# A change to a kernel

A Trainium2 kernel in raw Bass. Each change is traced through the code before it is run; then its result is given, and at the end why.

## The inputs

The reference program's inputs, by name, type and shape:

~~~text
L0_attn_inputs_embeds: float32 [8, 256, 128]
L0_attn_Wqkv: float32 [12, 384, 128]
L0_attn_bqkv: float32 [12, 384]
L0_attn_Wproj: float32 [12, 128, 128]
L0_attn_bproj: float32 [12, 128]
L0_ffn_q_w: float32 [128, 128]
L0_ffn_k_w: float32 [128, 128]
L0_ffn_v_w: float32 [128, 128]
L0_ffn_out_w: float32 [128, 128]
L0_ffn_gate_w: float32 [128, 128]
L0_ffn_gate_b: float32 [128]
L0_ffn_scale_w: float32 [16, 8]
L0_ffn_n1_g: float32 [128]
L0_ffn_n1_b: float32 [128]
L0_ffn_n2_g: float32 [128]
L0_ffn_n2_b: float32 [128]
L0_ffn_moe_gate_w: float32 [128, 8]
L0_ffn_moe_gate_b: float32 [8]
L0_ffn_w1: float32 [8, 128, 256]
L0_ffn_b1: float32 [8, 256]
L0_ffn_ln_g: float32 [8, 256]
L0_ffn_ln_b: float32 [8, 256]
L0_ffn_w2: float32 [8, 256, 128]
L0_ffn_b2: float32 [8, 128]
L0_ffn_res_scale: float32 [8]
~~~

## The kernel

This version passes the check below. Parts that the changes do not touch are left out, as marked.

~~~python
import numpy as np
import concourse.bass as bass
from concourse import mybir
from concourse.alu_op_type import AluOpType as ALU
from contextlib import ExitStack
fp32 = mybir.dt.float32
bf16 = mybir.dt.bfloat16
u32 = mybir.dt.uint32
ACT = mybir.ActivationFunctionType
AX = mybir.AxisListType
P = 128
B, T, C = 8, 256, 128
TT = T // P
NT = B * TT
L = 12
H = 16
HD = C // H
E, F = 8, 256
FC = F // P
GB = 4
Q4 = 4
QW = P // Q4
EPS = 1e-5
SCALE = float(np.float32(1.0) / np.sqrt(np.float32(HD)))
NS = (NT * P + (E - 1) * (P - 1)) // P
NX = NS + 2
NSLOT = 3
CBQ, CBP, CKT, CVT, CQT, CPT, CQN = 0, 1, 2, 2 + C, 2 + 2 * C, 2 + 3 * C, 2 + 4 * C
CQB = CQN + C
WCOLS = CQB
BQ = C + B
def build(nc, x_d, lw_d, lb_d, fw, consts, out_d):
    ctx = ExitStack()
    with ctx:
        def sb(name, shape, dt=fp32):
            return ctx.enter_context(nc.sbuf_tensor(name, shape, dt))
        def sem(name):
            return ctx.enter_context(nc.semaphore(name))
        X = sb("X", [P, B, TT, C])
        XT = sb("XT", [P, B, T])
        IR = sb("IR", [P, B, C])
        BR = sb("BR", [B, 2, 2 * C])
        KV = sb("KV", [P, 2 * C])
        MEAN = sb("MEAN", [P, B])
        MEAN0 = sb("MEAN0", [P, B])
        MSUM = sb("MSUM", [P, B])
        IDN = sb("IDN", [P, P])
        MASK = sb("MASK", [P, Q4, QW])
        DIAG = sb("DIAG", [B, B])
        AVG = sb("AVG", [P, P])
        arena = sb("ARENA", [P, 10752])
        at = [0]
        def piece(n, *dims):
            v = arena[:, at[0]:at[0] + n]
            at[0] += n
            names = "abcd"[:len(dims)]
            return v.rearrange(f"p ({' '.join(names)}) -> p {' '.join(names)}", **dict(zip(names, dims)))
        G = piece(B * C, B, C)
        RT = piece(B * C, B, C)
        IA = piece(2 * B * C, 2, B, C)
        U = piece(B * C, B, C)
        GV = piece(B * C, B, C)
        MF = piece(B * C, B, C)
        BT = piece(B * BQ, B, BQ)
        V8 = piece(B * C, B, C)
        WL = piece(2 * (WCOLS + B), 2, WCOLS + B)
        at[0] = 0
        HT = piece(NT * P, NT, P)
        QF = piece(NT * P, NT, P)
        QP = piece(3 * NT * P // 2, 3 * NT * P // 2).bitcast(bf16).rearrange("p (s t) -> p s t", s=3)
        KP = piece(3 * NT * P // 2, 3 * NT * P // 2).bitcast(bf16).rearrange("p (s t) -> p s t", s=3)
        KF = HT
        ON = HT
        OTS = sb("OTS", [P, 3, Q4, T])
        VT = sb("VT", [P, NT + TT, H, HD])
        VS = sb("VS", [P, NSLOT, TT, H, QW])
        PT = sb("PT", [P, 4, 2, T])
        STK = sb("STK", [P, 2, NSLOT, H, T], bf16)
        QS, KS = STK[:, 0], STK[:, 1]
        TH = sb("TH", [P, NT, P])
        X2 = sb("X2", [P, NT, C])
        NM = sb("NM", [P, NSLOT, H, TT])
        SHF = sb("SHF", [TT * H // 2, 2, P])
        SH = sb("SH", [TT * H // 2, 2, 3, P], bf16)
        RC = sb("RC", [P, 2, H])
        QW_ = {n: sb(n, [P, C]) for n in ("qw", "kw", "vw", "ow", "gw")}
        SWB = sb("SWB", [P, P])
        SWC = sb("SWC", [P, 1])
        GBH = sb("GBH", [P, 2])
        EM = sb("EM", [P, P])
        ROWS = sb("ROWS", [P, 4, C])
        MG = sb("MG", [P, E])
        ER = sb("ER", [P, 3, E])
        NH = sb("NH", [P, NT])
        ST = sb("ST", [P, NT, 6])
        MV = sb("MV", [P, NT, 2])
        VE = sb("VE", [P, NT])
        RS = sb("RS", [P, NT])
        OT = QF
        late = STK[:].rearrange("p a b c d -> p (a b c d)").bitcast(fp32)
        la = [0]
        def late_piece(n):
            la[0] += n
            return late[:, la[0] - n:la[0]]
        X2T = late_piece(NT * P)
        ACC = late_piece(NT * C).rearrange("p (n c) -> p n c", n=NT)
        XS = late_piece(4 * C).rearrange("p (u k c) -> p u k c", u=2, k=2)
        YS = late_piece(4 * C).rearrange("p (u k c) -> p u k c", u=2, k=2)
        XST = late_piece(4 * P).rearrange("p (u t) -> p u t", u=2)
        HN = late_piece(4 * F).rearrange("p (u k f) -> p u k f", u=2, k=2)
        GT = late_piece(4 * F).rearrange("p (u c t) -> p u c t", u=2, c=FC)
        W1 = sb("W1", [P, E, F])
        W2 = sb("W2", [P, E, FC, C])
        LNW = sb("LNW", [P, 2, FC, E])
# ... lines 115 to 119 left out
        ALF = sb("ALF", [3, 2])
# ... lines 121 to 124 left out
        NB = sb("NB", [P, NT])
        vals = VT[:].rearrange("p n h d -> p (n h d)")
        va = [0]
        def value_piece(n, a, b):
            va[0] += n
            return vals[:, va[0] - n:va[0]].rearrange("p (a b) -> p a b", a=a)
        RT8 = [value_piece(NT * E, NT, E) for n in range(3)]
        OH = value_piece((NT + 1) * E, NT + 1, E)
        BASE = value_piece(NT * E, NT, E)
        UNIT = value_piece(P * 2, 2, P)
        SC_ = value_piece(E * NT + E * E + NX, 1, E * NT + E * E + NX)[:, 0]
        FULL = value_piece(E * NT, E, NT)
        BEFORE = value_piece(E * E, E, E)
        LATER = value_piece(NX * (E - 2), NX, E - 2)
        TILES = SC_[:, 0:E * NT].rearrange("p (e k) -> p e k", e=E)
        LOWER = SC_[:, E * NT:E * NT + E * E].rearrange("p (e d) -> p e d", e=E)
        TILE = SC_[:, E * NT + E * E:]
        NTILE, START = sb("NTILE", [P, E]), sb("START", [P, E])
        SLOT, TEXP = sb("SLOT", [P, NT]), sb("TEXP", [P, NX])
        SLOTI = sb("SLOTI", [P, NT], u32)
        TEXPI = sb("TEXPI", [P, NX], u32)
        R1 = [sb(f"R1_{n}", [P, NT]) for n in range(6)]
        RSC = sb("RSC", [P, NT])
        WS = sb("WS", [P, NT])
        SW = sb("SW", [P, NT])
        PS = ctx.enter_context(nc.psum_tensor("PS", [P, 8, 512], fp32))
        scr = nc.dram_tensor("parts", (2, H, 3, HD, (NT + TT) * P), bf16).ap()
        xs_d = nc.dram_tensor("sorted_x2", (NS * P, C), fp32).ap()
        ys_d = nc.dram_tensor("sorted_outputs", (NS * P, C), fp32).ap()
        scm = nc.dram_tensor("shifts", (NSLOT, 3, H, T), bf16).ap()
        def bank(g, k):
            return PS[:, 4 * g + k, :]
        def batches(ap):
            return ap.rearrange("p (b c) -> p b c", b=GB)
# ... lines 159 to 161 left out
        s_zero = sem("pool_constants_set")
# ... lines 163 to 172 left out
        s_row = sem("mean_keys_values_done")
        s_kv = sem("mean_keys_values_copied")
        s_v8 = sem("mean_values_spread")
        s_qbd = sem("mean_queries_done")
        s_qb = sem("mean_queries_ready")
        s_k = sem("ktv_done")
        s_m = sem("ktv_masked")
        s_r = sem("rt_done")
        s_rt = sem("rt_ready")
# ... lines 182 to 191 left out
        s_stk0 = sem("stack_constants_set")
# ... lines 193 to 203 left out
        s_xtc = sem("x1t_copied")
        s_q = sem("queries_done")
        s_qf = sem("queries_copied")
        s_kd = sem("keys_done")
        s_kf = sem("keys_scaled")
        s_z = sem("query_scale_done")
        s_th = sem("query_scale_tanh")
        s_v = sem("values_done")
        s_vt = sem("values_copied")
        s_qs = sem("queries_scaled")
        s_swb = sem("scale_weights_spread")
        s_q1, s_q1r, s_q2, s_q3 = (sem(f"query_{n}") for n in ("part_1", "rest_1", "part_2", "part_3"))
        s_k1, s_k1r, s_k2, s_k3 = (sem(f"key_{n}") for n in ("part_1", "rest_1", "part_2", "part_3"))
        s_scr = sem("parts_stored")
# ... lines 218 to 255 left out
        s_zf = sem("sorted_rows_cleared")
# ... lines 257 to 283 left out
        NPAIR = NS // 2
        assert NS % 2 == 0 and NPAIR % 2 == 1
        def tile_experts(engine, first, n):
            return nc.values_load_multi_w_load_instructions(
                TEXPI[0:1, bass.ds(first, n)], engines=(engine,), min_val=0, max_val=E - 2,
                skip_runtime_bounds_check_because="it counts E - 2 comparisons")[1]
        def alone(engine, semaphore, value):
            engine.wait_ge(semaphore, value)
            engine.nop(nofuse=True)
        XN = X[:].rearrange("p b t c -> p (b t) c")
        cols = lambda i: slice(4 * P * i, 4 * P * (i + 1))
        flat = lambda ap: ap.rearrange("p a c -> p (a c)")
        XTF = XT[:].rearrange("p b t -> p (b t)")
        SROW = 3 * QW
        KEXP, KMAX = SROW + 3, 2 * QW + HD
        @block.sync
        def _(sp):
# ... lines 301 to 303 left out
            sp.dma_start(IDN[:], consts["ident"]).then_inc(s_const, 16)
            sp.dma_start(MASK[:], consts["mask"]).then_inc(s_const, 16)
            sp.dma_start(DIAG[:], consts["diag"]).then_inc(s_const, 16)
            sp.dma_start(B1F, fw["b1"].broadcast_to([3, E * F])).then_inc(s_eb, 16)
            sp.dma_start(ALF[:], consts["alf"]).then_inc(s_eb, 16)
            sp.dma_start(B2F, fw["b2"].broadcast_to([3, E * C])).then_inc(s_ebp, 16)
            for u in range(2):
                sp.dma_start(WL[:, u, 0:WCOLS], lw_d[u]).then_inc(s_w[u], 16)
                sp.dma_start(BR[:, u, :], lb_d[u:u + 1, :].broadcast_to([B, 2 * C])).then_inc(s_w[u], 16)
            sp.wait_ge(s_vsz, 1)
            sp.dma_start(xs_d.rearrange("(p n) c -> p (n c)", p=P), VS[:].rearrange("p a b c d -> p (a b c d)")[:, 0:NS * C]).then_inc(s_zf, 16)
            with sp.Fori(0, L // 2 - 1) as i:
                for u in range(2):
                    sp.wait_ge(s_mean, 2 * i + u + 2)
                    sp.dma_start(WL[:, u, 0:WCOLS], lw_d[bass.ds(2 * i + u + 2, 1)].rearrange("l p c -> p (l c)")).then_inc(s_w[u], 16)
                    sp.dma_start(BR[:, u, :], lb_d[bass.ds(2 * i + u + 2, 1), :].broadcast_to([B, 2 * C])).then_inc(s_w[u], 16)
            for n, w in QW_.items():
                sp.dma_start(w[:], fw[n]).then_inc(s_wf, 16)
            sp.dma_start(SWC[:], fw["swc"]).then_inc(s_wf, 16)
            sp.dma_start(EM[:], consts["em"]).then_inc(s_wf, 16)
            sp.dma_start(GBH[:, 0:1], fw["gb"]).then_inc(s_we, 16)
            sp.dma_start(ROWS[:], fw["rows"].broadcast_to([P, 4 * C]).rearrange("p (r c) -> p r c", r=4)).then_inc(s_we, 16)
            sp.dma_start(ER[:], fw["er"].broadcast_to([P, 3 * E]).rearrange("p (r c) -> p r c", r=3)).then_inc(s_we, 16)
            sp.dma_start(MG[:], fw["mg"]).then_inc(s_we, 16)
            sp.dma_start(W1[:], fw["w1"]).then_inc(s_we, 16)
            sp.dma_start(W2[:], fw["w2"]).then_inc(s_we, 16)
            sp.dma_start(LNW[:], fw["lnw"]).then_inc(s_we, 16)
            for i in range(4):
                sp.wait_ge(s_q3, i + 1)
                sp.wait_ge(s_k3, i + 1)
                for n, part in enumerate((QP, KP)):
                    for s in range(3):
                        sp.dma_start(scr[n, :, s, :, cols(i)], part[:, s, cols(i)]).then_inc(s_scr, 16)
            for n, part in enumerate((QP, KP)):
                for s in range(3):
                    sp.dma_start(scr[n, :, s, :, B * T:], part[:, s, (B - 1) * T:]).then_inc(s_scr, 16)
            def load_stack(n, slot):
                tok = bass.ds(n * T, T)
                q = scr[0, :, :, :, tok].rearrange("h s d t -> s d h t")
                k = scr[1, :, :, :, tok].rearrange("h s d t -> (s d) h t")
                row = 0
                for part, times in ((0, 3), (1, 2), (2, 1)):
                    for _ in range(times):
                        sp.dma_start(QS[HD * row:HD * (row + 1), slot], q[part]).then_inc(s_stk[slot], 16)
                        row += 1
                row = 0
                for parts in (3, 2, 1):
                    sp.dma_start(KS[HD * row:HD * (row + parts), slot], k[0:HD * parts]).then_inc(s_stk[slot], 16)
                    row += parts
            def load_shift(n, slot, half):
                heads = slice(half * H // 2, (half + 1) * H // 2)
                sp.wait_ge(s_shd, 2 * n + half + 1)
                sp.dma_start(scm[slot, :, heads, :].rearrange("s h (q t) -> (h q) s t", q=TT), SH[:, half]).then_inc(s_shs[half], 16)
                sp.wait_ge(s_shs[half], 16 * (n + 1))
                sp.dma_start(QS[SROW:SROW + 3, slot, heads, :], scm[slot, :, heads, :]).then_inc(s_shl[half], 16)
            sp.wait_ge(s_scr, 16 * 30)
            sp.wait_ge(s_stk0, 3)
            for n in range(NSLOT):
                load_stack(n, n)
            for half in range(2):
                load_shift(0, 0, half)
            def sp_step(i, c, last):
                b = NSLOT * i + c
                if not last and c > 0:
                    sp.wait_ge(s_qk, 16 * b)
                    load_stack(b + 2, (c + 2) % NSLOT)
                if not last:
                    for half in range(2):
                        load_shift(b + 1, (c + 1) % NSLOT, half)
            sp_step(0, 0, False)
            with sp.Fori(0, 2) as i:
                for u in range(3):
                    sp_step(i, 1 + u, False)
            sp.wait_ge(s_vs, NSLOT + 6)
            sp.dma_start(UNIT, consts["unit"].rearrange("p (a b) -> p a b", a=2)).then_inc(s_sc, 16)
            sp.dma_start(SC_, consts["slots"].broadcast_to([P, E * NT + E * E + NX])).then_inc(s_sc, 16)
            sp.wait_ge(s_sct, 16 * NT)
            def load_sorted(m, u):
                if not isinstance(m, int) or m > 1:
                    sp.wait_ge(s_xst, m + 1 - 2)
                sp.dma_start(XS[:, u], xs_d[bass.ds(2 * m * P, 2 * P)].rearrange("(k p) c -> p k c", k=2)).then_inc(s_xs[u], 16)
            def store_outputs(m, u):
                sp.wait_ge(s_yc, m + 1)
                sp.dma_start(ys_d[bass.ds(2 * m * P, 2 * P)].rearrange("(k p) c -> p k c", k=2), YS[:, u]).then_inc(s_ys[u], 16)
# ... lines 388 to 403 left out
        def _(pool):
            nc.gpsimd.memset(B2P[:], 0.0).then_inc(s_ebp, 1)
            nc.gpsimd.memset(VS[:], 0.0).then_inc(s_vsz, 1)
            nc.gpsimd.memset(KV[:], 0.0).then_inc(s_zero, 1)
            nc.gpsimd.memset(V8[:], 0.0).then_inc(s_zero, 1)
            pool.wait_ge(s_const, 64)
            nc.gpsimd.tensor_copy(RT[:], IDN[:].unsqueeze(1).broadcast_to([P, B, C])).then_inc(s_zero, 1)
            nc.gpsimd.tensor_copy(IA[:, 1], IDN[:].unsqueeze(1).broadcast_to([P, B, C])).then_inc(s_zero, 1)
            with pool.Fori(0, L) as l:
                pool.wait_ge(s_kv, l + 1)
                nc.gpsimd.tensor_tensor(V8[0:B], KV[0:B, C:].unsqueeze(1).broadcast_to([B, B, C]),
                                        DIAG[:].unsqueeze(2).broadcast_to([B, B, C]), ALU.mult).then_inc(s_v8, 1)
            nc.gpsimd.memset(NH[:], -0.5).then_inc(s_stk0, 1)
            nc.gpsimd.memset(VT[:, NT:], 0.0).then_inc(s_stk0, 1)
            pool.wait_ge(s_zf, 16)
            nc.gpsimd.memset(VS[:, :, :, :, HD:HD + 1], 1.0).then_inc(s_zero, 1)
            pool.wait_ge(s_zero, 6)
            nc.gpsimd.memset(STK[:].bitcast(u32), 0).then_inc(s_zero, 1)
            pool.wait_ge(s_zero, 7)
            nc.gpsimd.memset(KS[SROW:SROW + 3], 1.0).then_inc(s_stk0, 1)
            pool.wait_ge(s_stk0, 3)
            def rstd(i):
                t = slice(4 * i, 4 * i + 4)
                pool.wait_ge(s_mv, i + 1)
                nc.gpsimd.tensor_scalar(VE[:, t], MV[:, t, 1], EPS, None, ALU.add).then_inc(s_ve, 1)
                pool.wait_ge(s_ve, i + 1)
                nc.gpsimd.tensor_tensor(RS[:, t], VE[:, t], NH[:, t], ALU.pow).then_inc(s_rs, 1)
            for i in range(4):
                rstd(i)
            for i in range(4):
                k, c = flat(KF)[:, cols(i)], cols(i)
                pool.wait_ge(s_k1, i + 1)
                nc.gpsimd.tensor_tensor(k, k, KP[:, 0, c], ALU.subtract).then_inc(s_k1r, 1)
            for i in range(4):
                k, c = flat(KF)[:, cols(i)], cols(i)
                pool.wait_ge(s_k2, i + 1)
                nc.gpsimd.tensor_tensor(KP[:, 2, c], k, KP[:, 1, c], ALU.subtract).then_inc(s_k3, 1)
            def batch_values(b, slot):
                nc.gpsimd.tensor_copy(VS[:, slot, :, :, 0:HD], VT[:, bass.ds(b * TT, TT)]).then_inc(s_vs, 1)
            def shift_parts(n, half, first=False):
                m = 2 * n + half
                pool.wait_ge(s_shb, m + 1)
                if not first:
                    alone(pool, s_shs[half], 16 * n)
                else:
                    pool.wait_ge(s_vs, NSLOT)
                nc.gpsimd.tensor_copy(SH[:, half, 1], SHF[:, half]).then_inc(s_shc, 1)
                pool.wait_ge(s_shc, m + 1)
                nc.gpsimd.tensor_tensor(SH[:, half, 2], SHF[:, half], SH[:, half, 1], ALU.subtract).then_inc(s_shd, 1)
            pool.wait_ge(s_vt, 4)
            for b in range(NSLOT):
                batch_values(b, b)
            for half in range(2):
                shift_parts(0, half, True)
            def pool_step(i, c):
                b = NSLOT * i + c
                if c > 0:
                    pool.wait_ge(s_pv, 8 * b)
                    alone(pool, s_shd, 2 * b + 2)
                    batch_values(b + 2, (c + 2) % NSLOT)
                    pool.wait_ge(s_vs, b + 3)
                for half in range(2):
                    shift_parts(b + 1, half)
# ... lines 467 to 481 left out
            def hidden_rstd(m, u):
                alone(pool, s_mv2, m + 1)
                nc.gpsimd.tensor_scalar(VE2[:, u], MV2[:, u, :, 1], EPS, None, ALU.add).then_inc(s_ve2, 1)
                alone(pool, s_ve2, m + 1)
                nc.gpsimd.tensor_tensor(RS2[:, u], VE2[:, u], NH[:, 0:2], ALU.pow).then_inc(s_rs2, 1)
# ... lines 487 to 490 left out
            def gather(i):
                for n in range(4 * i, 4 * i + 4):
                    nc.gpsimd.indirect_dma_start(ACC[:, n, :], None, ys_d, bass.IndirectOffsetOnAxis(SLOTI[:, n:n + 1], 0)).then_inc(s_got[i], 16)
            def late_rstd(r, i):
                t = slice(4 * i, 4 * i + 4)
                pool.wait_ge(s_mv, 4 * r + i + 1)
                nc.gpsimd.tensor_scalar(VE[:, t], MV[:, t, 1], EPS, None, ALU.add).then_inc(s_ve, 1)
                pool.wait_ge(s_ve, 4 * r + i + 1)
                nc.gpsimd.tensor_tensor(RS[:, t], VE[:, t], NH[:, t], ALU.pow).then_inc(s_rs, 1)
# ... lines 500 to 517 left out
        def _(pe):
# ... lines 519 to 540 left out
            pe.wait_ge(s_xt, 4)
            pe.wait_ge(s_zero, 5)
            with pe.Fori(0, L // 2) as i:
                for u in range(2):
                    l = 2 * i + u
                    W = WL[:, u]
                    pe.wait_ge(s_w[u], 32 * i + 32)
                    pe.wait_ge(s_mean, l + 1)
                    for g in range(2):
# ... lines 550 to 553 left out
                    mm(bank(0, 3)[0:B, 0:2 * C], MEAN[:], W[:, CKT:CKT + 2 * C], start=True, stop=True).then_inc(s_row, 1)
                    mm(bank(1, 3)[:, 0:B], W[:, CQT:CQT + C], MEAN[:], start=True, stop=True).then_inc(s_qbd, 1)
                    pe.wait_ge(s_v8, l + 1)
                    for g in range(2):
                        pe.wait_ge(s_pc, 2 * l + g + 1)
                        for q in range(Q4):
# ... lines 560 to 564 left out
                    for g in range(2):
                        if g == 0:
                            pe.wait_ge(s_kv, l + 1)
                        else:
                            pe.wait_ge(s_qb, l + 1)
                        pe.wait_ge(s_rt, 2 * l + g + 1)
                        for b in range(GB):
                            n = GB * g + b
                            last = mm(bank(g, 3)[:, b * C:(b + 1) * C], IA[:, 1 - u, n, :], RT[:, n, :], start=True, stop=True)
                        last.then_inc(s_r, 1)
                    for g in range(2):
                        pe.wait_ge(s_m, 2 * l + g + 1)
                        for b in range(GB):
                            o = (b % 2) * BQ
# ... lines 579 to 623 left out
            for i in range(4):
                pe.wait_ge(s_xtc, i + 1)
                mm(PS[:, 4 + i, :], QW_["qw"][:], XTF[:, cols(i)], start=True, stop=True).then_inc(s_q, 1)
                mm(PS[:, i, :], QW_["kw"][:], XTF[:, cols(i)], start=True, stop=True).then_inc(s_kd, 1)
            pe.wait_ge(s_swb, 1)
            for i in range(4):
                pe.wait_ge(s_qf, i + 1)
                mm(PS[:, 4 + i, :], SWB[:], flat(QF)[:, cols(i)], start=True, stop=True).then_inc(s_z, 1)
            for i in range(4):
                pe.wait_ge(s_kf, i + 1)
                for k in range(4):
                    last = mm(PS[:, i, k * P:(k + 1) * P], XTF[:, (4 * i + k) * P:(4 * i + k + 1) * P], QW_["vw"][:], start=True, stop=True)
                last.then_inc(s_v, 1)
            def max_scores(M, j, slot, loaded):
                pe.wait_ge(s_stk[slot], 144 * loaded)
                if M is not None:
                    pe.wait_ge(s_max, M - 1)
                for k in range(4):
                    h = 4 * (j // 2) + k
                    last = mm(PS[:, 2 * (j % 2) + k // 2, (k % 2) * T:(k % 2 + 1) * T],
                              QS[0:KMAX, slot, h, (j % 2) * P:(j % 2 + 1) * P], KS[0:KMAX, slot, h, :], start=True, stop=True)
                last.then_inc(s_mxd, 1)
            def shift_rows(n, half, slot):
                pe.wait_ge(s_max, 8 * n + 4 * half + 4)
                nm = NM[:, slot, half * H // 2:(half + 1) * H // 2, :].rearrange("p h q -> p (h q)")
                nc.tensor.transpose(PS[0:H, 7, 0:P], nm, IDN[:]).then_inc(s_mt, 1)
            def pv(b, j, slot, first):
                if j == 0:
                    pe.wait_ge(s_vs, b + 1)
                pe.wait_ge(s_exp, 16 * b + 2 * j + 2)
                if j % 2 == 0 and not (first and j == 0):
                    pe.wait_ge(s_ot, 4 * b + j // 2)
                for k in range(4):
                    last = mm(PS[QW * k:QW * (k + 1), 6, 0:T], VS[:, slot, j % 2, 4 * (j // 2) + k, :],
                              PT[:, (2 * j + k // 2) % 4, k % 2, :], start=j % 2 == 0, stop=j % 2 == 1)
                last.then_inc(s_pv, 1)
            def out_tokens(b, qt, slot):
                pe.wait_ge(s_ot, 4 * b + 4)
                for g in range(Q4):
                    last = nc.tensor.transpose(PS[:, 7, g * P:(g + 1) * P], OTS[:, slot, g, qt * P:(qt + 1) * P], IDN[:])
                last.then_inc(s_tr, 1)
            for j in range(8):
                max_scores(j if j > 1 else None, j, 0, 1)
                if j == 5:
                    pe.wait_ge(s_vt, 4)
# ... lines 669 to 750 left out
            def turn_x(h, u):
                pe.wait_ge(s_xs[u], 16 * h + 16)
                for k in range(2):
                    last = nc.tensor.transpose(PS[:, 4 + u, k * P:(k + 1) * P], XS[:, u, k], IDN[:])
                last.then_inc(s_xst, 1)
            def hidden(m, u, x):
                pe.wait_ge(s_xsc, m + 1)
                for k in range(2):
                    out = PS[:, u, k * F:(k + 1) * F]
                    mm(out, ONE3[:], B1P[:, bass.ds(x[k] * F, F)], start=True, stop=False)
                    last = mm(out, XST[:, u, k * P:(k + 1) * P], W1[:, bass.ds(x[k], 1), :].rearrange("p o f -> p (o f)"),
                              start=False, stop=True)
                last.then_inc(s_h1, 1)
            def turn_hidden(m, u):
                pe.wait_ge(s_nrm, m + 1)
                for c in range(FC):
                    for k in range(2):
                        last = nc.tensor.transpose(PS[:, 2 + u, (2 * c + k) * P:(2 * c + k + 1) * P], HN[:, u, k, c * P:(c + 1) * P], IDN[:])
                last.then_inc(s_td, 1)
            def output(m, u, x):
                pe.wait_ge(s_gl, m + 1)
                for k in range(2):
                    out = PS[:, 6 + u, k * C:(k + 1) * C]
                    mm(out, ONE3[:], B2P[:, bass.ds(x[k] * C, C)], start=True, stop=False)
                    for c in range(FC):
                        last = mm(out, GT[:, u, c, k * P:(k + 1) * P], W2[:, bass.ds(x[k], 1), c, :].rearrange("p o c -> p (o c)"),
                                  start=False, stop=c == FC - 1)
                last.then_inc(s_y, 1)
# ... lines 779 to 805 left out
        def _(act):
# ... lines 807 to 813 left out
            with act.Fori(0, L) as l:
# ... lines 815 to 824 left out
                for g in range(2):
                    act.wait_ge(s_u, 2 * l + g + 1)
                    copy(U[:, GB * g:GB * (g + 1), :], batches(bank(g, 3))).then_inc(s_uc, 1)
            pe_bias = lambda i: MSUM[:, 2 * i:2 * i + 1]
            act.wait_ge(s_ms, 1)
# ... lines 830 to 835 left out
            for i in range(4):
                act.wait_ge(s_x1t, i + 1)
                copy(XTF[:, cols(i)], PS[:, i, :]).then_inc(s_xtc, 1)
            for i in range(4):
                act.wait_ge(s_kd, i + 1)
                nc.scalar.activation(flat(KF)[:, cols(i)], PS[:, i, :], ACT.Copy, scale=SCALE).then_inc(s_kf, 1)
            for i in range(4):
                act.wait_ge(s_kf, i + 1)
                copy(KP[:, 0, cols(i)], flat(KF)[:, cols(i)]).then_inc(s_k1, 1)
                act.wait_ge(s_z, i + 1)
                nc.scalar.activation(flat(TH[:])[:, cols(i)], PS[:, 4 + i, :], ACT.Tanh, scale=0.5).then_inc(s_th, 1)
            for i in range(4):
                act.wait_ge(s_qs, i + 1)
                copy(QP[:, 0, cols(i)], flat(QF)[:, cols(i)]).then_inc(s_q1, 1)
                act.wait_ge(s_k1r, i + 1)
                copy(KP[:, 1, cols(i)], flat(KF)[:, cols(i)]).then_inc(s_k2, 1)
            for i in range(4):
                act.wait_ge(s_q1r, i + 1)
                copy(QP[:, 1, cols(i)], flat(QF)[:, cols(i)]).then_inc(s_q2, 1)
            def copy_out(b, g, slot):
                act.wait_ge(s_pv, 8 * b + 2 * g + 2)
                copy(OTS[:, slot, g, :], PS[:, 6, 0:T]).then_inc(s_ot, 1)
            def act_step(i, c, first=False):
                b, r = NSLOT * i + c, c % NSLOT
# ... lines 860 to 888 left out
            def gelu(m, u, x):
                alone(act, s_td, m + 1)
                for k in range(2):
                    for c in range(FC):
                        o = nc.scalar.activation(GT[:, u, c, k * P:(k + 1) * P], PS[:, 2 + u, (2 * c + k) * P:(2 * c + k + 1) * P], ACT.Gelu,
                                                 scale=LNW[:, 0, c, bass.ds(x[k], 1)], bias=LNW[:, 1, c, bass.ds(x[k], 1)])
                o.then_inc(s_gl, 1)
            def copy_output(h, u, m):
                act.wait_ge(s_ys[u], 16 * h + 16)
                act.wait_ge(s_y, m + 1)
                copy(YS[:, u].rearrange("p k c -> p (k c)"), PS[:, 6 + u, 0:2 * C]).then_inc(s_yc, 1)
# ... lines 900 to 916 left out
        def _(dve):
# ... lines 918 to 933 left out
            for g in range(2):
                dve.wait_ge(s_mrow, g + 1)
                for t in range(TT):
# ... lines 937 to 939 left out
                    tt(xg, xg, batches(bank(g, 0)), ALU.subtract).then_inc(s_xc, 1)
            nc.vector.tensor_copy(MEAN[:], bank(0, 1)[:, 0:B]).then_inc(s_mean, 1)
            nc.vector.tensor_copy(MEAN0[:], bank(0, 1)[:, 0:B]).then_inc(s_zero, 1)
            for g in range(2):
                dve.wait_ge(s_gram, g + 1)
                nc.vector.tensor_copy(G[:, GB * g:GB * (g + 1), :], batches(bank(g, 2))).then_inc(s_g, 1)
            dve.wait_ge(s_zero, 5)
            with dve.Fori(0, L // 2) as i:
                for u in range(2):
                    l = 2 * i + u
                    dve.wait_ge(s_row, l + 1)
                    tt(KV[0:B, :], bank(0, 3)[0:B, 0:2 * C], BR[:, u, :], ALU.add).then_inc(s_kv, 1)
                    dve.wait_ge(s_qbd, l + 1)
                    nc.vector.tensor_scalar(WL[:, u, CQB:CQB + B], bank(1, 3)[:, 0:B], WL[:, u, CBQ:CBQ + 1], None, ALU.add).then_inc(s_qb, 1)
                    for g in range(2):
                        dve.wait_ge(s_k, 2 * l + g + 1)
                        for b in range(GB):
                            o = tt(MF[:, GB * g + b, :].rearrange("p (q j) -> p q j", q=Q4),
                                   bank(g, 2)[:, QW * b:QW * (b + 1)].unsqueeze(1).broadcast_to([P, Q4, QW]),
                                   MASK[:], ALU.mult)
                        o.then_inc(s_m, 1)
                    for g in range(2):
                        dve.wait_ge(s_a, 2 * l + g + 1)
                        tt(IA[:, u, GB * g:GB * (g + 1), :], batches(bank(g, 2)),
                           IDN[:].unsqueeze(1).broadcast_to([P, GB, C]), ALU.add).then_inc(s_ia, 1)
                    for g in range(2):
                        dve.wait_ge(s_ym, 2 * l + g + 1)
# ... lines 967 to 987 left out
            def statistics(src, i, k0):
                for k in range(4):
                    o = nc.vector.bn_stats(ST[:, 4 * i + k, :], src(k))
                o.then_inc(s_st, 1)
                dve.wait_ge(s_st, k0 + i + 1)
                for k in range(4):
                    o = nc.vector.bn_aggr(MV[:, 4 * i + k, :], ST[:, 4 * i + k, :])
                o.then_inc(s_mv, 1)
# ... lines 996 to 1005 left out
            for i in range(4):
                dve.wait_ge(s_q, i + 1)
                nc.vector.tensor_copy(flat(QF)[:, cols(i)], PS[:, 4 + i, :]).then_inc(s_qf, 1)
            for i in range(4):
                q = flat(QF)[:, cols(i)]
                dve.wait_ge(s_v, i + 1)
                nc.vector.tensor_copy(VT[:, 4 * i:4 * i + 4].rearrange("p n h d -> p (n h d)"), PS[:, i, :]).then_inc(s_vt, 1)
                dve.wait_ge(s_th, i + 1)
                nc.vector.scalar_tensor_tensor(q, flat(TH[:])[:, cols(i)], 1.0, q, ALU.add, ALU.mult).then_inc(s_qs, 1)
            for i in range(4):
                q = flat(QF)[:, cols(i)]
                dve.wait_ge(s_q1, i + 1)
                tt(q, q, QP[:, 0, cols(i)], ALU.subtract).then_inc(s_q1r, 1)
            for i in range(4):
                dve.wait_ge(s_q2, i + 1)
                tt(QP[:, 2, cols(i)], flat(QF)[:, cols(i)], QP[:, 1, cols(i)], ALU.subtract).then_inc(s_q3, 1)
            def take_max(M, j, slot):
                dve.wait_ge(s_mxd, M + 1)
                g = 4 * (j // 2)
                nc.vector.tensor_reduce(NM[:, slot, g:g + 4, j % 2],
                                        PS[:, 2 * (j % 2):2 * (j % 2) + 2, :].rearrange("p k (h t) -> p (k h) t", h=2),
                                        AX.X, ALU.max, negate=True).then_inc(s_max, 1)
            def shift_part(n, half, first=False):
                m = 2 * n + half
                dve.wait_ge(s_mt, m + 1)
                if not first:
                    dve.wait_ge(s_shs[half], 16 * n)
                nc.vector.tensor_copy(SH[:, half, 0], PS[0:H, 7, 0:P]).then_inc(s_sha, 1)
                dve.wait_ge(s_sha, m + 1)
                tt(SHF[:, half], PS[0:H, 7, 0:P], SH[:, half, 0], ALU.subtract).then_inc(s_shb, 1)
            def normalise(b, qt):
                dve.wait_ge(s_tr, 2 * b + qt + 1)
                o = PS[:, 7, :].rearrange("p (h d) -> p h d", d=QW)
                nc.vector.reciprocal(RC[:, qt, :], o[:, :, HD]).then_inc(s_rc, 1)
                dve.wait_ge(s_rc, 2 * b + qt + 1)
                tt(ON[:, bass.ds(2 * b + qt, 1), :].rearrange("p o (h d) -> p (o h) d", d=HD), o[:, :, 0:HD],
                   RC[:, qt, :].unsqueeze(2).broadcast_to([P, H, HD]), ALU.mult).then_inc(s_on, 1)
# ... lines 1043 to 1096 left out
            def link(ins):
                chain[0] += 1
                ins.then_inc(s_rch, 1)
                dve.wait_ge(s_rch, chain[0])
# ... lines 1101 to 1146 left out
            def copy_x(m, u):
                dve.wait_ge(s_xst, m + 1)
                if not isinstance(m, int) or m > 1:
                    dve.wait_ge(s_h1, m + 1 - 2)
                nc.vector.tensor_copy(XST[:, u], PS[:, 4 + u, 0:2 * P]).then_inc(s_xsc, 1)
            def hidden_statistics(m, u):
                dve.wait_ge(s_h1, m + 1)
                for k in range(2):
                    o = nc.vector.bn_stats(ST2[:, u, k, :], PS[:, u, k * F:(k + 1) * F])
                o.then_inc(s_st2, 1)
                alone(dve, s_st2, m + 1)
                for k in range(2):
                    o = nc.vector.bn_aggr(MV2[:, u, k, :], ST2[:, u, k, :])
                o.then_inc(s_mv2, 1)
            def hidden_normalise(m, u):
                dve.wait_ge(s_rs2, m + 1)
                for k in range(2):
                    o = nc.vector.tensor_scalar(HN[:, u, k, :], PS[:, u, k * F:(k + 1) * F], MV2[:, u, k, 0:1], RS2[:, u, k:k + 1],
                                                ALU.subtract, ALU.mult)
                o.then_inc(s_nrm, 1)
# ... lines 1167 to 1201 left out
def host_consts():
    mask = np.zeros((P, Q4, QW), np.float32)
    for i in range(P):
        q = i // QW
        a = (i % QW) // HD * HD
        mask[i, q, a:a + HD] = SCALE
    return {"avg": np.full((P, P), 1.0 / T, np.float32), "ident": np.eye(P, dtype=np.float32), "mask": mask,
            "diag": (np.eye(B) * T).astype(np.float32),
            "alf": np.array([[0, 0], [-1, 0], [-1, -1]], np.float32),
            "unit": np.concatenate([np.triu(np.ones((P, P)), 1), np.ones((P, P))], axis=1).astype(np.float32),
            "slots": np.concatenate([np.tile(P * np.arange(NT), E), np.tril(np.ones((E, E)), -1).reshape(-1), np.arange(NX)])[None].astype(np.float32),
            "em": np.kron(np.eye(H), np.ones((HD, HD))).astype(np.float32)}
def layer_pack(Wqkv, bqkv, Wproj, bproj):
    t = lambda a: np.swapaxes(a, 1, 2)
    Wq, Wk, Wv = Wqkv[:, :C], Wqkv[:, C:2 * C], Wqkv[:, 2 * C:]
    lw = np.ascontiguousarray(np.concatenate([bqkv[:, :C, None], bproj[:, :, None], t(Wk), t(Wv), t(Wq), t(Wproj), Wq], axis=2))
    return lw, np.ascontiguousarray(bqkv[:, C:])
def kernel(**inputs):
# ... lines 1220 to 1240 left out
    aps = {k[3:]: nc.dram_tensor(k, v.shape, mybir.dt.from_np(v.dtype), kind="ExternalInput").ap() for k, v in arrays.items()}
    out = nc.dram_tensor("out", (B, T, C), fp32, kind="ExternalOutput").ap()
# ... lines 1243 to 1246 left out
~~~

## The check

Each version is built for the chip and then run in the instruction-level simulator with its race detector on. The run must end, and the outputs must be finite and agree with the reference within bounds. A version can fail by a data race, a semaphore race, a deadlock, NaN or inf, wrong values, a read of memory that it has not written, or a refusal by the build. The simulator fills memory that was never written with NaN and refuses most reads of bytes that still belong to an earlier tile.

## Change 1, to the kernel above

~~~diff
--- before.py
+++ after.py
@@ -214,7 +214,7 @@
         s_swb = sem("scale_weights_spread")
         s_q1, s_q1r, s_q2, s_q3 = (sem(f"query_{n}") for n in ("part_1", "rest_1", "part_2", "part_3"))
         s_k1, s_k1r, s_k2, s_k3 = (sem(f"key_{n}") for n in ("part_1", "rest_1", "part_2", "part_3"))
-        s_scr = sem("parts_stored")
+        s_scr = [sem(f"parts_stored_{u}") for u in range(2)]
         s_stk = [sem(f"stack_loaded_{u}") for u in range(NSLOT)]
         s_mxd = sem("max_scores_done")
         s_max = sem("maxima_taken")
@@ -312,6 +312,9 @@
                 sp.dma_start(BR[:, u, :], lb_d[u:u + 1, :].broadcast_to([B, 2 * C])).then_inc(s_w[u], 16)
             sp.wait_ge(s_vsz, 1)
             sp.dma_start(xs_d.rearrange("(p n) c -> p (n c)", p=P), VS[:].rearrange("p a b c d -> p (a b c d)")[:, 0:NS * C]).then_inc(s_zf, 16)
+            for n in range(2):
+                sp.dma_start(scr[n, :, :, :, B * T:].rearrange("h s d t -> (h s d) t").rearrange("(p r) t -> p r t", r=3),
+                             VS[:].rearrange("p a b c d -> p (a b c d)").bitcast(bf16)[:, 0:3 * T].rearrange("p (r t) -> p r t", r=3)).then_inc(s_zf, 16)
             with sp.Fori(0, L // 2 - 1) as i:
                 for u in range(2):
                     sp.wait_ge(s_mean, 2 * i + u + 2)
@@ -328,15 +331,13 @@
             sp.dma_start(W1[:], fw["w1"]).then_inc(s_we, 16)
             sp.dma_start(W2[:], fw["w2"]).then_inc(s_we, 16)
             sp.dma_start(LNW[:], fw["lnw"]).then_inc(s_we, 16)
-            for i in range(4):
-                sp.wait_ge(s_q3, i + 1)
-                sp.wait_ge(s_k3, i + 1)
+            def store_parts(half):
+                sp.wait_ge(s_q3, 2 * half + 2)
+                sp.wait_ge(s_k3, 2 * half + 2)
+                t = slice(half * B // 2 * T, (half + 1) * B // 2 * T)
                 for n, part in enumerate((QP, KP)):
-                    for s in range(3):
-                        sp.dma_start(scr[n, :, s, :, cols(i)], part[:, s, cols(i)]).then_inc(s_scr, 16)
-            for n, part in enumerate((QP, KP)):
-                for s in range(3):
-                    sp.dma_start(scr[n, :, s, :, B * T:], part[:, s, (B - 1) * T:]).then_inc(s_scr, 16)
+                    for r in range(3):
+                        sp.dma_start(scr[n, :, r, :, t], part[:, r, t]).then_inc(s_scr[half], 16)
             def load_stack(n, slot):
                 tok = bass.ds(n * T, T)
                 q = scr[0, :, :, :, tok].rearrange("h s d t -> s d h t")
@@ -356,10 +357,14 @@
                 sp.dma_start(scm[slot, :, heads, :].rearrange("s h (q t) -> (h q) s t", q=TT), SH[:, half]).then_inc(s_shs[half], 16)
                 sp.wait_ge(s_shs[half], 16 * (n + 1))
                 sp.dma_start(QS[SROW:SROW + 3, slot, heads, :], scm[slot, :, heads, :]).then_inc(s_shl[half], 16)
-            sp.wait_ge(s_scr, 16 * 30)
-            sp.wait_ge(s_stk0, 3)
-            for n in range(NSLOT):
+            store_parts(0)
+            sp.wait_ge(s_stk0, 5)
+            sp.wait_ge(s_scr[0], 16 * 6)
+            load_stack(0, 0)
+            store_parts(1)
+            for n in range(1, NSLOT):
                 load_stack(n, n)
+            sp.wait_ge(s_scr[1], 16 * 6)
             for half in range(2):
                 load_shift(0, 0, half)
             def sp_step(i, c, last):
@@ -409,19 +414,14 @@
             pool.wait_ge(s_const, 64)
             nc.gpsimd.tensor_copy(RT[:], IDN[:].unsqueeze(1).broadcast_to([P, B, C])).then_inc(s_zero, 1)
             nc.gpsimd.tensor_copy(IA[:, 1], IDN[:].unsqueeze(1).broadcast_to([P, B, C])).then_inc(s_zero, 1)
-            with pool.Fori(0, L) as l:
-                pool.wait_ge(s_kv, l + 1)
-                nc.gpsimd.tensor_tensor(V8[0:B], KV[0:B, C:].unsqueeze(1).broadcast_to([B, B, C]),
-                                        DIAG[:].unsqueeze(2).broadcast_to([B, B, C]), ALU.mult).then_inc(s_v8, 1)
             nc.gpsimd.memset(NH[:], -0.5).then_inc(s_stk0, 1)
             nc.gpsimd.memset(VT[:, NT:], 0.0).then_inc(s_stk0, 1)
-            pool.wait_ge(s_zf, 16)
-            nc.gpsimd.memset(VS[:, :, :, :, HD:HD + 1], 1.0).then_inc(s_zero, 1)
-            pool.wait_ge(s_zero, 6)
-            nc.gpsimd.memset(STK[:].bitcast(u32), 0).then_inc(s_zero, 1)
-            pool.wait_ge(s_zero, 7)
+            nc.gpsimd.memset(STK[:].bitcast(u32), 0).then_inc(s_stk0, 1)
+            pool.wait_ge(s_zf, 48)
+            nc.gpsimd.memset(VS[:, :, :, :, HD:HD + 1], 1.0).then_inc(s_stk0, 1)
+            pool.wait_ge(s_stk0, 4)
             nc.gpsimd.memset(KS[SROW:SROW + 3], 1.0).then_inc(s_stk0, 1)
-            pool.wait_ge(s_stk0, 3)
+            pool.wait_ge(s_stk0, 5)
             def rstd(i):
                 t = slice(4 * i, 4 * i + 4)
                 pool.wait_ge(s_mv, i + 1)
@@ -430,14 +430,15 @@
                 nc.gpsimd.tensor_tensor(RS[:, t], VE[:, t], NH[:, t], ALU.pow).then_inc(s_rs, 1)
             for i in range(4):
                 rstd(i)
-            for i in range(4):
-                k, c = flat(KF)[:, cols(i)], cols(i)
-                pool.wait_ge(s_k1, i + 1)
-                nc.gpsimd.tensor_tensor(k, k, KP[:, 0, c], ALU.subtract).then_inc(s_k1r, 1)
-            for i in range(4):
-                k, c = flat(KF)[:, cols(i)], cols(i)
-                pool.wait_ge(s_k2, i + 1)
-                nc.gpsimd.tensor_tensor(KP[:, 2, c], k, KP[:, 1, c], ALU.subtract).then_inc(s_k3, 1)
+            for half in range(2):
+                for i in (2 * half, 2 * half + 1):
+                    k, c = flat(KF)[:, cols(i)], cols(i)
+                    pool.wait_ge(s_k1, i + 1)
+                    nc.gpsimd.tensor_tensor(k, k, KP[:, 0, c], ALU.subtract).then_inc(s_k1r, 1)
+                for i in (2 * half, 2 * half + 1):
+                    k, c = flat(KF)[:, cols(i)], cols(i)
+                    pool.wait_ge(s_k2, i + 1)
+                    nc.gpsimd.tensor_tensor(KP[:, 2, c], k, KP[:, 1, c], ALU.subtract).then_inc(s_k3, 1)
             def batch_values(b, slot):
                 nc.gpsimd.tensor_copy(VS[:, slot, :, :, 0:HD], VT[:, bass.ds(b * TT, TT)]).then_inc(s_vs, 1)
             def shift_parts(n, half, first=False):
@@ -540,38 +541,39 @@
                 last.then_inc(s_xct, 1)
             pe.wait_ge(s_xt, 4)
             pe.wait_ge(s_zero, 5)
+            def rt_product(l, u, g):
+                if g == 0:
+                    pe.wait_ge(s_kv, l + 1)
+                else:
+                    pe.wait_ge(s_qb, l + 1)
+                pe.wait_ge(s_rt, 2 * l + g + 1)
+                for n in range(GB * g, GB * (g + 1)):
+                    last = mm(bank(g, 3)[:, (n % GB) * C:(n % GB + 1) * C], IA[:, 1 - u, n, :], RT[:, n, :], start=True, stop=True)
+                last.then_inc(s_r, 1)
             with pe.Fori(0, L // 2) as i:
                 for u in range(2):
                     l = 2 * i + u
                     W = WL[:, u]
                     pe.wait_ge(s_w[u], 32 * i + 32)
                     pe.wait_ge(s_mean, l + 1)
+                    mm(bank(0, 3)[0:B, 0:2 * C], MEAN[:], W[:, CKT:CKT + 2 * C], start=True, stop=True).then_inc(s_row, 1)
+                    mm(bank(1, 3)[:, 0:B], W[:, CQT:CQT + C], MEAN[:], start=True, stop=True).then_inc(s_qbd, 1)
                     for g in range(2):
                         pe.wait_ge(s_g, 2 * l + g + 1)
                         for b in range(GB):
                             last = mm(bank(g, 0)[:, b * C:(b + 1) * C], G[:, GB * g + b, :], W[:, CVT:CVT + C], start=True, stop=True)
                         last.then_inc(s_p, 1)
-                    mm(bank(0, 3)[0:B, 0:2 * C], MEAN[:], W[:, CKT:CKT + 2 * C], start=True, stop=True).then_inc(s_row, 1)
-                    mm(bank(1, 3)[:, 0:B], W[:, CQT:CQT + C], MEAN[:], start=True, stop=True).then_inc(s_qbd, 1)
-                    pe.wait_ge(s_v8, l + 1)
+                    rt_product(l, u, 0)
                     for g in range(2):
                         pe.wait_ge(s_pc, 2 * l + g + 1)
+                        pe.wait_ge(s_v8, 2 * l + g + 1)
                         for q in range(Q4):
                             quad = slice(QW * q, QW * (q + 1))
                             out = bank(g, 2)[quad, 0:GB * QW].rearrange("p (b j) -> p b j", b=GB)
                             mm(out, W[:, CKT + QW * q:CKT + QW * (q + 1)], GV[:, GB * g:GB * (g + 1), quad], start=True, stop=False)
                             last = mm(out, KV[:, quad], V8[:, GB * g:GB * (g + 1), quad], start=False, stop=True)
                         last.then_inc(s_k, 1)
-                    for g in range(2):
-                        if g == 0:
-                            pe.wait_ge(s_kv, l + 1)
-                        else:
-                            pe.wait_ge(s_qb, l + 1)
-                        pe.wait_ge(s_rt, 2 * l + g + 1)
-                        for b in range(GB):
-                            n = GB * g + b
-                            last = mm(bank(g, 3)[:, b * C:(b + 1) * C], IA[:, 1 - u, n, :], RT[:, n, :], start=True, stop=True)
-                        last.then_inc(s_r, 1)
+                    rt_product(l, u, 1)
                     for g in range(2):
                         pe.wait_ge(s_m, 2 * l + g + 1)
                         for b in range(GB):
@@ -621,14 +623,16 @@
                     last = nc.tensor.transpose(PS[:, i, k * P:(k + 1) * P], XN[:, 4 * i + k, :], IDN[:])
                 last.then_inc(s_x1t, 1)
             pe.wait_ge(s_wf, 16 * 7)
-            for i in range(4):
-                pe.wait_ge(s_xtc, i + 1)
-                mm(PS[:, 4 + i, :], QW_["qw"][:], XTF[:, cols(i)], start=True, stop=True).then_inc(s_q, 1)
-                mm(PS[:, i, :], QW_["kw"][:], XTF[:, cols(i)], start=True, stop=True).then_inc(s_kd, 1)
-            pe.wait_ge(s_swb, 1)
-            for i in range(4):
-                pe.wait_ge(s_qf, i + 1)
-                mm(PS[:, 4 + i, :], SWB[:], flat(QF)[:, cols(i)], start=True, stop=True).then_inc(s_z, 1)
+            for half in range(2):
+                for i in (2 * half, 2 * half + 1):
+                    pe.wait_ge(s_xtc, i + 1)
+                    mm(PS[:, 4 + i, :], QW_["qw"][:], XTF[:, cols(i)], start=True, stop=True).then_inc(s_q, 1)
+                    mm(PS[:, i, :], QW_["kw"][:], XTF[:, cols(i)], start=True, stop=True).then_inc(s_kd, 1)
+                if half == 0:
+                    pe.wait_ge(s_swb, 1)
+                for i in (2 * half, 2 * half + 1):
+                    pe.wait_ge(s_qf, i + 1)
+                    mm(PS[:, 4 + i, :], SWB[:], flat(QF)[:, cols(i)], start=True, stop=True).then_inc(s_z, 1)
             for i in range(4):
                 pe.wait_ge(s_kf, i + 1)
                 for k in range(4):
@@ -662,10 +666,10 @@
                 for g in range(Q4):
                     last = nc.tensor.transpose(PS[:, 7, g * P:(g + 1) * P], OTS[:, slot, g, qt * P:(qt + 1) * P], IDN[:])
                 last.then_inc(s_tr, 1)
+            pe.wait_ge(s_vt, 4)
             for j in range(8):
                 max_scores(j if j > 1 else None, j, 0, 1)
                 if j == 5:
-                    pe.wait_ge(s_vt, 4)
                     shift_rows(0, 0, 0)
             pe.wait_ge(s_shb, 1)
             shift_rows(0, 1, 0)
@@ -836,22 +840,25 @@
             for i in range(4):
                 act.wait_ge(s_x1t, i + 1)
                 copy(XTF[:, cols(i)], PS[:, i, :]).then_inc(s_xtc, 1)
-            for i in range(4):
-                act.wait_ge(s_kd, i + 1)
-                nc.scalar.activation(flat(KF)[:, cols(i)], PS[:, i, :], ACT.Copy, scale=SCALE).then_inc(s_kf, 1)
-            for i in range(4):
-                act.wait_ge(s_kf, i + 1)
-                copy(KP[:, 0, cols(i)], flat(KF)[:, cols(i)]).then_inc(s_k1, 1)
-                act.wait_ge(s_z, i + 1)
-                nc.scalar.activation(flat(TH[:])[:, cols(i)], PS[:, 4 + i, :], ACT.Tanh, scale=0.5).then_inc(s_th, 1)
-            for i in range(4):
-                act.wait_ge(s_qs, i + 1)
-                copy(QP[:, 0, cols(i)], flat(QF)[:, cols(i)]).then_inc(s_q1, 1)
-                act.wait_ge(s_k1r, i + 1)
-                copy(KP[:, 1, cols(i)], flat(KF)[:, cols(i)]).then_inc(s_k2, 1)
-            for i in range(4):
-                act.wait_ge(s_q1r, i + 1)
-                copy(QP[:, 1, cols(i)], flat(QF)[:, cols(i)]).then_inc(s_q2, 1)
+            for half in range(2):
+                two = (2 * half, 2 * half + 1)
+                for i in two:
+                    act.wait_ge(s_kd, i + 1)
+                    nc.scalar.activation(flat(KF)[:, cols(i)], PS[:, i, :], ACT.Copy, scale=SCALE).then_inc(s_kf, 1)
+                for i in two:
+                    act.wait_ge(s_kf, i + 1)
+                    copy(KP[:, 0, cols(i)], flat(KF)[:, cols(i)]).then_inc(s_k1, 1)
+                for i in two:
+                    act.wait_ge(s_z, i + 1)
+                    nc.scalar.activation(flat(TH[:])[:, cols(i)], PS[:, 4 + i, :], ACT.Tanh, scale=0.5).then_inc(s_th, 1)
+                for i in two:
+                    act.wait_ge(s_k1r, i + 1)
+                    copy(KP[:, 1, cols(i)], flat(KF)[:, cols(i)]).then_inc(s_k2, 1)
+                    act.wait_ge(s_qs, i + 1)
+                    copy(QP[:, 0, cols(i)], flat(QF)[:, cols(i)]).then_inc(s_q1, 1)
+                for i in two:
+                    act.wait_ge(s_q1r, i + 1)
+                    copy(QP[:, 1, cols(i)], flat(QF)[:, cols(i)]).then_inc(s_q2, 1)
             def copy_out(b, g, slot):
                 act.wait_ge(s_pv, 8 * b + 2 * g + 2)
                 copy(OTS[:, slot, g, :], PS[:, 6, 0:T]).then_inc(s_ot, 1)
@@ -951,13 +958,15 @@
                     tt(KV[0:B, :], bank(0, 3)[0:B, 0:2 * C], BR[:, u, :], ALU.add).then_inc(s_kv, 1)
                     dve.wait_ge(s_qbd, l + 1)
                     nc.vector.tensor_scalar(WL[:, u, CQB:CQB + B], bank(1, 3)[:, 0:B], WL[:, u, CBQ:CBQ + 1], None, ALU.add).then_inc(s_qb, 1)
+                    dve.wait_ge(s_kv, l + 1)
+                    for g in range(2):
+                        tt(V8[0:B, GB * g:GB * (g + 1)], KV[0:B, C:].unsqueeze(1).broadcast_to([B, GB, C]),
+                           DIAG[:, GB * g:GB * (g + 1)].unsqueeze(2).broadcast_to([B, GB, C]), ALU.mult).then_inc(s_v8, 1)
                     for g in range(2):
                         dve.wait_ge(s_k, 2 * l + g + 1)
-                        for b in range(GB):
-                            o = tt(MF[:, GB * g + b, :].rearrange("p (q j) -> p q j", q=Q4),
-                                   bank(g, 2)[:, QW * b:QW * (b + 1)].unsqueeze(1).broadcast_to([P, Q4, QW]),
-                                   MASK[:], ALU.mult)
-                        o.then_inc(s_m, 1)
+                        tt(MF[:, GB * g:GB * (g + 1), :].rearrange("p b (q j) -> p b q j", q=Q4),
+                           bank(g, 2)[:, 0:GB * QW].rearrange("p (b j) -> p b j", b=GB).unsqueeze(2).broadcast_to([P, GB, Q4, QW]),
+                           MASK[:].unsqueeze(1).broadcast_to([P, GB, Q4, QW]), ALU.mult).then_inc(s_m, 1)
                     for g in range(2):
                         dve.wait_ge(s_a, 2 * l + g + 1)
                         tt(IA[:, u, GB * g:GB * (g + 1), :], batches(bank(g, 2)),
@@ -1003,22 +1012,25 @@
                     o = nc.vector.tensor_scalar(XN[:, n, :], PS[:, 4 + i, k * P:(k + 1) * P], MV[:, n, 0:1], RS[:, n:n + 1],
                                                 ALU.subtract, ALU.mult)
                 o.then_inc(s_x1, 1)
-            for i in range(4):
-                dve.wait_ge(s_q, i + 1)
-                nc.vector.tensor_copy(flat(QF)[:, cols(i)], PS[:, 4 + i, :]).then_inc(s_qf, 1)
-            for i in range(4):
-                q = flat(QF)[:, cols(i)]
+            for half in range(2):
+                two = (2 * half, 2 * half + 1)
+                for i in two:
+                    dve.wait_ge(s_q, i + 1)
+                    nc.vector.tensor_copy(flat(QF)[:, cols(i)], PS[:, 4 + i, :]).then_inc(s_qf, 1)
+                for i in two:
+                    q = flat(QF)[:, cols(i)]
+                    dve.wait_ge(s_th, i + 1)
+                    nc.vector.scalar_tensor_tensor(q, flat(TH[:])[:, cols(i)], 1.0, q, ALU.add, ALU.mult).then_inc(s_qs, 1)
+                for i in two:
+                    q = flat(QF)[:, cols(i)]
+                    dve.wait_ge(s_q1, i + 1)
+                    tt(q, q, QP[:, 0, cols(i)], ALU.subtract).then_inc(s_q1r, 1)
+                for i in two:
+                    dve.wait_ge(s_q2, i + 1)
+                    tt(QP[:, 2, cols(i)], flat(QF)[:, cols(i)], QP[:, 1, cols(i)], ALU.subtract).then_inc(s_q3, 1)
+            for i in range(4):
                 dve.wait_ge(s_v, i + 1)
                 nc.vector.tensor_copy(VT[:, 4 * i:4 * i + 4].rearrange("p n h d -> p (n h d)"), PS[:, i, :]).then_inc(s_vt, 1)
-                dve.wait_ge(s_th, i + 1)
-                nc.vector.scalar_tensor_tensor(q, flat(TH[:])[:, cols(i)], 1.0, q, ALU.add, ALU.mult).then_inc(s_qs, 1)
-            for i in range(4):
-                q = flat(QF)[:, cols(i)]
-                dve.wait_ge(s_q1, i + 1)
-                tt(q, q, QP[:, 0, cols(i)], ALU.subtract).then_inc(s_q1r, 1)
-            for i in range(4):
-                dve.wait_ge(s_q2, i + 1)
-                tt(QP[:, 2, cols(i)], flat(QF)[:, cols(i)], QP[:, 1, cols(i)], ALU.subtract).then_inc(s_q3, 1)
             def take_max(M, j, slot):
                 dve.wait_ge(s_mxd, M + 1)
                 g = 4 * (j // 2)
~~~

### Trace

1. Hunks in order.
 - `s_scr` becomes two semaphores.
 - SP: two zero DMAs from VS into the pad tokens of `scr`, on `s_zf`.
 - SP: `store_parts(half)` replaces the four-part loop and the pad copies; stack 0 loads between the halves; `s_stk0` target becomes 5.
 - Pool: V8 loop removed; memsets regrouped on `s_stk0`, `s_zf` target 48; K parts in halves.
 - PE: `rt_product`; row and query products ahead of the P products; `s_v8` per g; Q/K/Z in halves; `s_vt` wait ahead of `max_scores`.
 - ACT: K, tanh and parts in halves.
 - DVE: V8 product, one MF op per g, Q halves, VT copies last.

2. Pad DMA shapes. `scr[n, :, :, :, B * T:]` is (16, 3, 8, 256), since (NT+TT)*P − 2048 = 256. The merge of h, s, d gives 384 rows = 128×3, and strides allow it (h = 3·s, s = 8·d). The source is 768 bf16 per partition out of 3072 fp32 of VS, zeroed before `s_vsz`. Both sides are bf16 [128, 3, 256].

3. Does the VS ones-memset overwrite VS under these DMAs? `s_zf` gets 16×3 = 48 and `pool.wait_ge(s_zf, 48)` stands before that memset. No partial sum of three DMAs can reach 48, so every DMA has landed.

4. Counts of `s_stk0`: NH 1, VT 2, STK 3, VS 4, then the wait for 4, KS 5. All four earlier memsets must have finished before KS, which matters because the Trainium skill's GPSIMD page says successive Pool instructions are no barrier between cores. `s_zero` now totals KV, V8, RT, IA and MEAN0 = 5, which meets the printed `s_zero, 5` waits on PE and DVE.

5. Are the pads stored before load_stack(8) reads them? SP does not wait on `s_zf` itself, but `sp.wait_ge(s_stk0, 5)` follows Pool's wait for 48. The last load is b + 2 with i = 1, c = 3: 3+3+2 = 8, i.e. tokens 2048 to 2303, exactly the pads. Zeros there give finite scores in place of a copy of batch 7, and only eight batches exist.

6. `store_parts`: half 0 is tokens 0 to 1023, half 1 is 1024 to 2047. Six DMAs give 96 on each semaphore, and 96 is the target. Batches 0, 1, 2 end at token 768, inside half 0, so loading 1 and 2 before the wait on `s_scr[1]` reads finished bytes. Batches 3 to 8 come after that wait. One `s_stk[slot]` load remains 6+3 DMAs, 144.

7. V8 on DVE. KV is written with `s_kv`, and `dve.wait_ge(s_kv, l + 1)` precedes the read, so the same-engine read-after-write has its semaphore. The WAR against PE's layer l−1 reads of V8 and KV: DVE waited for `s_k` 2(l−1)+2 in that layer. DIAG reaches DVE through Pool's `s_const` 64 and `s_zero` 5. V8[0:8, 4g:4g+4], KV and DIAG all have shape [8, 4, 128] and start at partition 0. `s_v8` reaches 2l+2 per layer; PE waits for 2l+g+1: 1, 2 at l = 0; 13, 14 at l = 6; 23, 24 at l = 11.

8. MF as one op: the PSUM source has steps b 32, q 0, j 1; MASK has b 0 with q, j dense; MF is dense. That is three free dims, which fits the three 3-D patterns the Trainium skill's DVE page gives for the two-tensor layout, with one PSUM input. The product layout `p (b j)` matches columns 32b.

9. Row and query products now precede the `s_g` waits. Do they hit bank(g,3) while ACT still copies U from it in the prior layer? `copy(U[...]...)` increments `s_uc`. The consumer of U lies in PE lines left out; U in SBUF feeds later products of that layer in PE's own stream, and `s_mean` is also waited for. The printed lines do not show an overlap; the unseen wait stays unknown. In layer 0, `s_xt` 4 stands before. Within the layer, `rt_product` 0 rewrites bank(0,3) after `s_kv`, `rt_product` 1 rewrites bank(1,3) after `s_qb`; both are completions of the DVE reads.

10. Could the order rt0, k, rt1 deadlock? DVE needs only `s_row` and `s_qbd` to give `s_kv`, `s_qb` and `s_v8`; both are issued first. `s_rt` and `s_pc` come from unprinted lines. rt0 needs no K result of its layer that is visible. KV reads in K wait for `s_v8`, which follows `s_kv`.

11. Q/K halves. PE half 0: q0 to bank 4, k0 to bank 0, q1 to 5, k1 to 1, then `s_swb`, z0, z1. The producer of `s_swb` is not in the printed Q/K blocks of ACT, DVE or Pool, which are complete there, and the kernel before the change passes with its `s_swb` wait ahead of the Z products that those blocks need, so it cannot lie behind half 1. ACT: KF 0, 1; KP0 0, 1; tanh 0, 1; KP1 after Pool's `s_k1r`; QP0 after `s_qs`; QP1. DVE: copies 0, 1; `s_th`; `s_q1`; `s_q2`. Each need is earlier in its partner's stream, and half 1 repeats with counts 3 and 4. No cycle.

12. In-place hazards in that block: DVE rewrites QF only after `s_th`, which follows `s_z`, so PE's read of QF has ended. Pool rewrites KF after `s_k1`. The third parts read QF or KF through `s_q2` or `s_k2`, which follow the rests.

13. PSUM after it. V writes bank i after `s_kf` i+1. DVE copies VT last, but `pe.wait_ge(s_vt, 4)` now precedes the first score write to banks 0 to 3. Stack 0 needs only half 0, so could bank 7 be transposed into while ACT reads z3? DVE reaches VT only after `s_th` 4, so `s_vt` 4 covers banks 4 to 7 as well.

14. ON shares KF: could normalise overwrite tokens Pool still splits? The first `load_shift` follows `s_scr[1]`, hence `s_k3` 4, and the exponentials need the shifts. Closed.

15. STK is now zeroed early. Its printed late views are written only after attention; where `B1F` and `B2F` live is in left-out lines, so no claim is made for them.

16. Forecast: every printed dependency closes. The riskiest new access is the early score write to banks 0 to 3, closed by `pe.wait_ge(s_vt, 4)`; a residual doubt rests on bank(g,3) at the layer boundary. A pass is expected.

Verdict before the run: it passes the check (chance of passing: 80 in 100).

### Result

The version passed the check.

## Why change 1 passed

A near version failed with a data race:

~~~text
PsumBankConflict: PSUM bank conflict (core 0): PE WRITE(PS) and the earlier DVE READ(PS) both use PSUM bank 0, partitions 0-31, and nothing orders them: the earlier instruction is DVE instruction #238 and engine PE is only synchronized with DVE instructions through #231.
Prior Instruction I-3852 : DVE TensorCopy wait:S[values_done]>=1 out=[dt.float32@VT_set:[[2304, 128], [1, 512]]] in=[dt.float32@PS_set:[[4096, 128], [1, 512]]]  update:S[values_copied]++1
[cut]
~~~

From that version to this one:

~~~diff
--- before.py
+++ after.py
@@ -667,8 +667,8 @@
                     last = nc.tensor.transpose(PS[:, 7, g * P:(g + 1) * P], OTS[:, slot, g, qt * P:(qt + 1) * P], IDN[:])
                 last.then_inc(s_tr, 1)
+            pe.wait_ge(s_vt, 4)
             for j in range(8):
                 max_scores(j if j > 1 else None, j, 0, 1)
                 if j == 5:
-                    pe.wait_ge(s_vt, 4)
                     shift_rows(0, 0, 0)
             pe.wait_ge(s_shb, 1)
~~~

The place most exposed is the first `max_scores` write into banks 0 to 3. Change 1 moves the copies of the value products, `nc.vector.tensor_copy(VT[...], PS[:, i, :])`, to the end of DVE's query work, and lets stack 0 load after `s_scr[0]`, so the stack wait covers only half 0. For j = 0 `max_scores` waits on `s_stk[slot]` alone and writes banks 0 and 1, which DVE may still be reading.

`pe.wait_ge(s_vt, 4)` ahead of the `for j in range(8)` loop closes this: `s_vt` reaches 4 only when all four bank copies are complete. The near version has that wait inside `if j == 5:`, after six calls (j = 0 to 5) have already been issued into banks 0 to 3. Its message names that pair: a PE write and the DVE TensorCopy that waits on `values_done` at 1 and increments `values_copied`, in bank 0, partitions 0-31.

In the kernel before the change the wait also stood at j == 5. There all stacks loaded after `s_scr` reached 480, which needs `s_q3` at 4, and DVE issued those query ops after the VT copies.

The rule comes from the message, and from the PSUM skill page: two engines on one bank and quadrant must be ordered.

The trace in hindsight. The forecast was right. Step 13 decided it: the VT copies come last, stack 0 needs only half 0, and the moved wait covers the score writes. Step 9 rested on left-out lines for the layer boundary on bank(g,3), steps 10 and 11 partly on unprinted producers, and step 15 made no claim about `B1F` and `B2F`. The pass settles the bank(g,3) doubt for the simulated run, not for the chip.

To carry over. When a change moves a PSUM evacuation later in one engine's stream and lets a consumer start from partial data, check that the next PE write to each of those banks waits on the evacuation's own semaphore or on one that still implies it, not on one that only used to imply it.
